# A change to a kernel

A Trainium2 kernel in Tile. Each change is traced through the code before it is run; then its result is given, and at the end why.

## The inputs

From the reference program:

~~~python
kernel_name = 'mk_xattn_ffn_d1_seqx_r2_6088c4'
~~~

The reference program's inputs, by name, type and shape:

~~~text
x: float32 [2, 2048, 512]
ctx_1024: float32 [2, 128, 512]
mask_Bx1xSxS2_fk0: float32 [2, 1, 2048, 128]
L0_xattn_wq_w: float32 [512, 512]
L0_xattn_wq_b: float32 [512]
L0_xattn_wk_w: float32 [512, 512]
L0_xattn_wk_b: float32 [512]
L0_xattn_wv_w: float32 [512, 512]
L0_xattn_wv_b: float32 [512]
L0_xattn_wo_w: float32 [512, 512]
L0_xattn_wo_b: float32 [512]
L0_ffn_w_freq_real: float32 [512, 512]
L0_ffn_w_freq_imag: float32 [512, 512]
L0_ffn_bias: float32 [512]
~~~

## The kernel

This version passes the check below.

~~~python
import math
from contextlib import ExitStack
import concourse.bass as bass
import concourse.tile as tile
from concourse import mybir
from concourse.masks import make_identity
from concourse._compat import with_exitstack
FP = mybir.dt.float32
AF = mybir.ActivationFunctionType
ALU = mybir.AluOpType
AX = mybir.AxisListType
P = 128
LN_EPS = 1e-5
MASKED = -1e9
UNIT = -MASKED
@with_exitstack
def kernel_body(
    ctx: ExitStack,
    tc: tile.TileContext,
    x: bass.AP,
    enc: bass.AP,
    mask: bass.AP,
    wq_w: bass.AP,
    wq_b: bass.AP,
    wk_w: bass.AP,
    wk_b: bass.AP,
    wv_w: bass.AP,
    wv_b: bass.AP,
    wo_w: bass.AP,
    wo_b: bass.AP,
    wf_re: bass.AP,
    wf_im: bass.AP,
    ffn_b: bass.AP,
    dft_cos: bass.AP,
    dft_sin: bass.AP,
    out: bass.AP,
):
    nc = tc.nc
    B, S, D = x.shape
    K = enc.shape[1]
    DH = 32
    H = D // DH
    NC = D // P
    NR = P // DH
    HH = H // 2
    TG = 4
    GQ = TG * P
    assert K == P and S % GQ == 0 and NC == 4 and NR == 4
    SCALE = 1.0 / math.sqrt(DH)
    const = ctx.enter_context(tc.tile_pool(name="const", bufs=1))
    big = ctx.enter_context(tc.tile_pool(name="big", bufs=1))
    work = ctx.enter_context(tc.tile_pool(name="work", bufs=2))
    small = ctx.enter_context(tc.tile_pool(name="small", bufs=4))
    ps_sc = ctx.enter_context(
        tc.tile_pool(name="ps_sc", bufs=2, space=bass.MemoryType.PSUM)
    )
    ps_tp = ctx.enter_context(
        tc.tile_pool(name="ps_tp", bufs=2, space=bass.MemoryType.PSUM)
    )
    ps_mm = ctx.enter_context(
        tc.tile_pool(name="ps_mm", bufs=2, space=bass.MemoryType.PSUM)
    )
    HD = D // 2
    HC = NC // 2
    def big_tile(tag, bufs, name):
        return big.tile([P, NC, D], FP, tag=tag, bufs=bufs, name=name)
    def chunks(rows):
        return rows.rearrange("(c p) n -> p c n", p=P)
    def const_tile(shape, name):
        return const.tile(shape, FP, tag=name, name=name)
    ident = const_tile([P, P], "ident")
    make_identity(nc, ident)
    ctx.enter_context(tc.manual_schedule())
    flip = const_tile([P, P], "flip")
    nc.vector.tensor_copy(flip, ident[:, P - 1 :: -1])
    power = const_tile([P, TG], "power")
    nc.vector.memset(power, -0.5)
    ngroups = B * S // GQ
    last = ngroups - 1
    def place(i):
        return divmod(i * GQ, S)
    rows, groups, masks = {}, {}, {}
    def load_rows(i):
        b, q0 = place(i)
        rows[i] = []
        for t in range(TG):
            xt = work.tile([P, D], FP, tag="rows", bufs=TG, name=f"rows_{i}_{t}")
            nc.sync.dma_start(xt, x[b, q0 + t * P : q0 + (t + 1) * P, :])
            rows[i].append(xt)
    def load_residual(i):
        b, q0 = place(i)
        xs = groups[i] = big_tile("x", 2, f"x_{i}")
        for t in range(TG):
            nc.sync.dma_start(xs[:, t, :], x[b, q0 + t * P : q0 + (t + 1) * P, :])
    def load_mask(i):
        b, q0 = place(i)
        mt = masks[i] = work.tile([P, TG, K], FP, tag="mask", name=f"mask_{i}")
        nc.sync.dma_start(
            mt, mask[b, 0, q0 : q0 + GQ, :].rearrange("(t p) k -> p t k", p=P)
        )
    bk = const_tile([P, NC], "bk")
    bq = const_tile([P, NC], "bq")
    wk = big_tile("qT", 2, "wk")
    wv = big_tile("qT", 2, "wv")
    wq = const_tile([P, NC, D], "wq")
    nc.scalar.dma_start(wk[:, :HC, :], chunks(wk_w[:HD, :]))
    enc_sb = []
    for b in range(B):
        e = work.tile([P, D], FP, tag="norm", bufs=3, name=f"enc_{b}")
        nc.sync.dma_start(e, enc[b])
        enc_sb.append(e)
    nc.sync.dma_start(wk[:, HC:, :], chunks(wk_w[HD:, :]))
    nc.scalar.dma_start(bk, wk_b.rearrange("(c p) -> p c", p=P))
    nc.scalar.dma_start(bq, wq_b.rearrange("(c p) -> p c", p=P))
    nc.scalar.dma_start(wq, chunks(wq_w))
    load_rows(0)
    load_mask(0)
    load_rows(1)
    nc.sync.dma_start(wv, chunks(wv_w))
    bv = const_tile([P, D], "bv")
    nc.sync.dma_start(bv, wv_b.partition_broadcast(P))
    wr = big_tile("x", 2, "wr")
    wi = big_tile("x", 2, "wi")
    row0 = const_tile([1, 2, D], "row0")
    nc.sync.dma_start(row0[:, 0, :], wf_re[0:1, :])
    nc.sync.dma_start(row0[:, 1, :], wf_im[0:1, :])
    nc.sync.dma_start(wr[:, :HC, :], chunks(wf_re[1 : HD + 1, :]))
    nc.sync.dma_start(wr[:, HC:, :], chunks(wf_re[HD:, :]))
    nc.sync.dma_start(wi[:, :HC, :], chunks(wf_im[1 : HD + 1, :]))
    nc.sync.dma_start(wi[:, HC:, :], chunks(wf_im[HD:, :]))
    dft = big_tile("pt", 6, "dft")
    nc.sync.dma_start(dft[:, :HC, :], chunks(dft_cos[HD:, :]))
    nc.sync.dma_start(dft[:, HC:, :], chunks(dft_sin[HD:, :]))
    wo = const_tile([P, NC, D], "wo")
    nc.sync.dma_start(wo, chunks(wo_w))
    bo = const_tile([P, D], "bo")
    nc.sync.dma_start(bo, wo_b.partition_broadcast(P))
    bf = const_tile([P, D], "bf")
    nc.sync.dma_start(bf, ffn_b.partition_broadcast(P))
    def transpose_rows(dst, src, name, eng):
        ps = ps_tp.tile([P, NC, P], FP, tag="tp", name=f"tp_{name}")
        for c in range(NC):
            nc.tensor.transpose(ps[:, c, :], src[:, c * P : (c + 1) * P], ident)
        if eng is nc.scalar:
            nc.scalar.copy(dst, ps)
        else:
            eng.tensor_copy(dst, ps)
    def chain(name, lhs, rhs, width=D):
        ps = ps_mm.tile([P, D], FP, tag="mm", name=name)
        for c in range(NC):
            nc.tensor.matmul(
                ps[:, :width], lhs(c), rhs(c), start=(c == 0), stop=(c == NC - 1)
            )
        return ps[:, :width]
    def statistics(xt, mv, name):
        st = small.tile([P, 6], FP, tag="st", name=f"st_{name}")
        nc.vector.bn_stats(st, xt)
        nc.vector.bn_aggr(mv, st)
    def inverse_deviations(rstd, var):
        nc.gpsimd.tensor_scalar(rstd, var, LN_EPS, None, ALU.add)
        nc.gpsimd.tensor_tensor(rstd, rstd, power[:, : rstd.shape[1]], ALU.pow)
    def normalize(dst, src, mv, rstd):
        nc.vector.tensor_scalar(
            dst, src, mv[:, 0:1], rstd, ALU.subtract, ALU.mult
        )
    rels, stats, xnTs, qTs = {}, {}, {}, {}
    def relative(i, t, eng):
        xt = rows[i][t]
        d = work.tile([P, D], FP, tag="rel", bufs=4, name=f"rel_{i}_{t}")
        eng.tensor_scalar(d, xt, xt[:, 0:1], None, ALU.subtract)
        rels.setdefault(i, []).append(d)
    def query_statistics(i, first, end):
        if first == 0:
            mv = small.tile([P, TG, 2], FP, tag="mv", name=f"mv_{i}")
            rstd = small.tile([P, TG], FP, tag="rstd", name=f"rstd_{i}")
            stats[i] = mv, rstd
        mv, rstd = stats[i]
        for t in range(first, end):
            statistics(rels[i][t], mv[:, t, :], f"a{i}_{t}")
        if i == 0:
            inverse_deviations(rstd[:, first:end], mv[:, first:end, 1])
        elif end == TG:
            inverse_deviations(rstd, mv[:, :, 1])
    def query_norm(i, t):
        mv, rstd = stats[i]
        normalize(rels[i][t], rels[i][t], mv[:, t, :], rstd[:, t : t + 1])
    def query_transposes(i, t):
        if t == 0:
            xnTs[i] = big_tile("xnT", 1, f"xnT_{i}")
        transpose_rows(
            xnTs[i][:, :, t * P : (t + 1) * P], rels[i][t], f"a{i}_{t}", nc.scalar
        )
    class Queries:
        def __init__(self, i, g):
            self.i, self.g = i, g
        def pe(self):
            i, g = self.i, self.g
            if g == 0:
                qTs[i] = big_tile("qT", 2, f"qT_{i}")
            self.ps = chain(
                f"q_{i}_{g}",
                lambda c: wq[:, c, g * P : (g + 1) * P],
                lambda c: xnTs[i][:, c, :],
            )
        def evict(self):
            nc.scalar.activation(
                qTs[self.i][:, self.g, :],
                self.ps,
                AF.Identity,
                bias=bq[:, self.g : self.g + 1],
            )
        on_vector = False
    weights = {}
    def scores(i, t):
        b = place(i)[0]
        sc = [
            ps_sc.tile([P, 2, NC, K], FP, tag="sc", name=f"sc_{i}_{t}_{hf}")
            for hf in range(2)
        ]
        for g in range(NC):
            for r in range(NR):
                rows = slice(r * DH, (r + 1) * DH)
                nc.tensor.matmul(
                    sc[r // 2][:, r % 2, g, :],
                    qTs[i][rows, g, t * P : (t + 1) * P],
                    kT[rows, g, b * K : (b + 1) * K],
                    start=True,
                    stop=True,
                )
        return sc
    class Softmax:
        def __init__(self, i, t, hf, sc):
            self.n = f"{i}_{t}_{hf}"
            self.sc = sc
            self.mrow = masks[i][:, t, :].unsqueeze(1).to_broadcast([P, HH, K])
        def masked(self):
            self.w = work.tile([P, HH, K], FP, tag="w", bufs=5, name=f"w_{self.n}")
            nc.vector.tensor_tensor(
                self.w, self.sc.rearrange("p r g k -> p (r g) k"), self.mrow, ALU.mult
            )
        def maxima(self):
            w = self.w
            nc.vector.scalar_tensor_tensor(w, w, 0.0, w, ALU.is_equal, ALU.subtract)
            self.nmax = small.tile([P, HH], FP, tag="nmax", name=f"nmax_{self.n}")
            nc.vector.tensor_reduce(self.nmax, w, AX.X, ALU.min)
            nc.vector.tensor_scalar(self.nmax, self.nmax, UNIT, None, ALU.mult)
        def exponentials(self):
            w = self.w
            self.den = small.tile([P, HH], FP, tag="den", name=f"den_{self.n}")
            for h in range(HH):
                nc.scalar.activation(
                    w[:, h, :],
                    w[:, h, :],
                    AF.Exp,
                    bias=self.nmax[:, h : h + 1],
                    scale=-UNIT,
                    accum_out=self.den[:, h : h + 1],
                )
        def divided(self):
            w = self.w
            rden = small.tile([P, HH], FP, tag="rden", name=f"rden_{self.n}")
            nc.vector.reciprocal(rden, self.den)
            nc.gpsimd.tensor_tensor(
                w, w, rden.unsqueeze(2).to_broadcast([P, HH, K]), ALU.mult
            )
    pts = {}
    def transposed_weights(i, t, first, end):
        if t == 0 and first == 0:
            pts[i] = [big_tile("pt", 6, f"pt_{i}_{g}") for g in range(NC)]
        ws = weights[i, t]
        for g in range(first, end):
            ps = ps_tp.tile([P, NR, P], FP, tag="tp", name=f"tpw_{i}_{t}_{g}")
            for r in range(NR):
                nc.tensor.transpose(
                    ps[:, r, :], ws[r // 2].w[:, (r % 2) * NC + g, :], ident
                )
            nc.scalar.copy(pts[i][g][:, :, t * P : (t + 1) * P], ps)
    cTs = {}
    def context(i, first, end):
        b = place(i)[0]
        if first == 0:
            cTs[i] = big_tile("cT", 1, f"cT_{i}")
        cT = cTs[i]
        for g in range(first, end):
            ps = ps_mm.tile([P, GQ], FP, tag="mm", name=f"c_{i}_{g}")
            for r in range(NR):
                h = g * NR + r
                nc.tensor.matmul(
                    ps[r * DH : (r + 1) * DH, :],
                    v[:, b, h * DH : (h + 1) * DH],
                    pts[i][g][:, r, :],
                    start=True,
                    stop=True,
                )
            nc.scalar.copy(cT[:, g, :], ps)
    def output_bias(i):
        xs = groups[i]
        for t in range(TG):
            nc.gpsimd.tensor_tensor(xs[:, t, :], xs[:, t, :], bo, ALU.add)
    fstats = {}
    class Project:
        def __init__(self, i, t):
            self.i, self.t = i, t
        def pe(self):
            i, t = self.i, self.t
            self.ps = chain(
                f"o_{i}_{t}",
                lambda c: cTs[i][:, c, t * P : (t + 1) * P],
                lambda c: wo[:, c, :],
            )
        def evict(self):
            xt = groups[self.i][:, self.t, :]
            nc.vector.tensor_tensor(xt, self.ps, xt, ALU.add)
        on_vector = True
    def ffn_statistics(i, t):
        n = f"f{i}_{t}"
        mv = small.tile([P, 2], FP, tag="mvf", name=f"mv_{n}")
        rstd = small.tile([P, 1], FP, tag="rstdf", name=f"rstd_{n}")
        statistics(groups[i][:, t, :], mv, n)
        inverse_deviations(rstd, mv[:, 1:2])
        fstats[i, t] = mv, rstd
    norms, nTs = {}, {}
    def ffn_norm(i, t):
        xt = groups[i][:, t, :]
        mv, rstd = fstats.pop((i, t))
        n = work.tile([P, D], FP, tag="norm", bufs=3, name=f"norm_f{i}_{t}")
        normalize(n, xt, mv, rstd)
        nc.gpsimd.tensor_tensor(xt, xt, bf, ALU.add)
        norms[i, t] = n
    def ffn_transposes(i, t):
        nTs[i, t] = work.tile([P, NC, P], FP, tag="nT", name=f"nT_{i}_{t}")
        transpose_rows(nTs[i, t], norms.pop((i, t)), f"f{i}_{t}", nc.scalar)
    class Ffn:
        def __init__(self, i, t):
            self.i, self.t = i, t
        def pe(self):
            nT = nTs.pop((self.i, self.t))
            self.ps = chain(
                f"y_{self.i}_{self.t}",
                lambda c: nT[:, c, :],
                lambda c: m_ffn[:, c, :],
            )
        def evict(self):
            b, q0 = place(self.i)
            xt = groups[self.i][:, self.t, :]
            nc.vector.tensor_tensor(xt, self.ps, xt, ALU.add)
            nc.sync.dma_start(
                out[b, q0 + self.t * P : q0 + (self.t + 1) * P, :], xt
            )
        on_vector = True
    encT = work.tile([P, NC, B * K], FP, tag="w", bufs=5, name="encT")
    kT = const_tile([P, NC, B * K], "kT")
    v = const_tile([P, B, D], "v")
    def keys():
        nc.scalar.mul(bk, bk, SCALE / UNIT)
        for b in range(B):
            transpose_rows(
                encT[:, :, b * K : (b + 1) * K], enc_sb[b], f"enc_{b}", nc.vector
            )
        for g in range(NC):
            ps = chain(
                f"k_{g}",
                lambda c: wk[:, c, g * P : (g + 1) * P],
                lambda c: encT[:, c, :],
                B * K,
            )
            nc.scalar.activation(
                kT[:, g, :], ps, AF.Identity, bias=bk[:, g : g + 1], scale=SCALE / UNIT
            )
    class Values:
        def __init__(self, b):
            self.b = b
        def pe(self):
            self.ps = chain(
                f"v_{self.b}",
                lambda c: encT[:, c, self.b * K : (self.b + 1) * K],
                lambda c: wv[:, c, :],
            )
        def evict(self):
            nc.vector.tensor_tensor(v[:, self.b, :], self.ps, bv, ALU.add)
        on_vector = True
    m_ffn = const_tile([P, NC, D], "m_ffn")
    half = big_tile("pt", 6, "half")
    cols = big.tile([P, 4, HC, HD], FP, tag="cT", bufs=1, name="cols")
    class FoldRows:
        def __init__(self, name, t, other, sign, c):
            self.name, self.t, self.other, self.sign = name, t, other, sign
            self.c = c
        def pe(self):
            t, c = self.t, self.c
            self.low = ps_mm.tile([P, D], FP, tag="mm", name=f"low_{self.name}_{c}")
            nc.tensor.matmul(
                self.low, flip, t[:, HC - 1 - c, :], start=True, stop=True
            )
        def evict(self):
            t, c = self.t, self.c
            total, high = t[:, HC - 1 - c, :], t[:, HC + c, :]
            nc.vector.tensor_tensor(total, self.low, high, ALU.add)
            if c == 0:
                nc.vector.tensor_copy(total[0:1, :], high[0:1, :])
            nc.vector.tensor_tensor(high, high, self.low, ALU.subtract)
            if c == 0:
                nc.vector.tensor_scalar(
                    high[0:1, :], row0[:, self.other, :], self.sign, None, ALU.mult
                )
        on_vector = True
    def fold_columns():
        up, down = slice(HD + 1, D), slice(HD - 1, 0, -1)
        rp, rm, ip, im = wr[:, :HC, :], wr[:, HC:, :], wi[:, :HC, :], wi[:, HC:, :]
        for k, (x1, x2, op, first) in enumerate(
            (
                (rp[:, :, up], rp[:, :, down], ALU.add, rp[:, :, HD : HD + 1]),
                (im[:, :, up], im[:, :, down], ALU.add, im[:, :, HD : HD + 1]),
                (ip[:, :, down], ip[:, :, up], ALU.subtract, rp[:, :, 0:1]),
                (rm[:, :, up], rm[:, :, down], ALU.subtract, im[:, :, 0:1]),
            )
        ):
            nc.vector.tensor_tensor(cols[:, k, :, 1:], x1, x2, op)
            nc.vector.tensor_copy(cols[:, k, :, 0:1], first)
    class Half:
        def __init__(self, what, g):
            self.what, self.g = what, g
        def pe(self):
            what, g = self.what, self.g
            self.ps = chain(
                f"half_{what}_{g}",
                lambda i: cols[
                    :,
                    2 * what + i // HC,
                    HC - 1 - i if i < HC else i - HC,
                    g * P : (g + 1) * P,
                ],
                lambda i: dft[:, i, :],
            )
        def evict(self):
            nc.scalar.copy(half[:, self.what * HC + self.g, :], self.ps)
        on_vector = False
    class FfnMatrix:
        def __init__(self, g):
            self.g = g
        def pe(self):
            g = self.g
            self.ps = chain(
                f"m_{g}",
                lambda i: half[:, i, g * P : (g + 1) * P],
                lambda i: dft[:, i, :],
            )
        def evict(self):
            nc.scalar.mul(m_ffn[:, self.g, :], self.ps, 1.0 / D)
        on_vector = False
    carried = []
    def run(job):
        job.pe()
        job.evict()
    def call(work):
        for f, *args in work:
            f(*args)
    def slot(i, t, chains, turned=None, early=(), pool=(), on_a=(), on_b=(), on_c=(), end=()):
        first, second, third = chains
        sc = scores(i, t)
        halves = weights[i, t] = [Softmax(i, t, hf, sc[hf]) for hf in range(2)]
        halves[0].masked()
        while carried:
            carried.pop(0).evict()
        call(pool)
        call(early)
        halves[0].maxima()
        def start(job):
            if job:
                job.pe()
                if not job.on_vector:
                    job.evict()
        def finish(job):
            if job and job.on_vector:
                job.evict()
        start(first)
        if turned:
            transposed_weights(*turned, 0, NC // 2)
        halves[0].exponentials()
        halves[1].masked()
        finish(first)
        call(on_a)
        halves[1].maxima()
        start(second)
        if turned:
            transposed_weights(*turned, NC // 2, NC)
        halves[1].exponentials()
        halves[0].divided()
        finish(second)
        call(on_b)
        if third:
            third.pe()
            if end:
                third.evict()
            else:
                carried.append(third)
        call(end)
        halves[1].divided()
        call(on_c)
    keys()
    for t in range(TG):
        relative(0, t, nc.vector)
        query_statistics(0, t, t + 1)
        if t > 0:
            query_norm(0, t - 1)
    query_norm(0, TG - 1)
    for t in range(TG):
        query_transposes(0, t)
        relative(1, t, nc.gpsimd)
    query_statistics(1, 0, TG)
    for t in range(TG):
        query_norm(1, t)
    folds = [
        FoldRows(name, w, other, sign, c)
        for name, w, other, sign in (("wr", wr, 1, -1.0), ("wi", wi, 0, 1.0))
        for c in range(HC)
    ]
    for g in range(NC):
        run(Queries(0, g))
        if g > 0:
            run(folds[g - 1])
    halves_of = [Half(what, g) for what in range(2) for g in range(HC)]
    m = [FfnMatrix(g) for g in range(NC)]
    none = [None] * TG
    for i in range(ngroups):
        p, pp, n, nn = i - 1, i - 2, i + 1, i + 2
        has_n, has_nn = n <= last, nn <= last
        q = [Queries(n, g) for g in range(NC)] if has_n else none
        q_nn = Queries(nn, 0) if has_nn else None
        o = [Project(p, t) for t in range(TG)] if p >= 0 else none
        f_pp = [Ffn(pp, t) for t in range(TG)] if pp >= 0 else none
        f_p = Ffn(p, 0) if p >= 0 else None
        if i == 0:
            first, second = [Values(0), Values(1), q[0]], [q[1], q[2], q[3]]
            third, fourth = halves_of[:3], [halves_of[3], m[0], q_nn]
        else:
            if i == 1:
                first, second = [m[1], m[2], q[1]], [q[2], q[3], m[3]]
            else:
                first, second = [f_pp[1], f_pp[2], q[1]], [q[2], q[3], f_pp[3]]
            third, fourth = o[:3], [o[3], f_p, q_nn]
            if not has_n:
                first, second = [f_pp[1], f_pp[2], None], [f_pp[3], o[0], None]
                third, fourth = [o[1], o[2], None], [o[3], f_p, None]
        def ahead(*work):
            return list(work) if has_nn else []
        def behind(*work):
            return list(work) if p >= 0 else []
        def before(*work):
            return list(work) if pp >= 0 else []
        call(ahead((load_rows, nn)))
        if has_n:
            load_mask(n)
        call(before((load_residual, p)))
        slot(
            i,
            0,
            first,
            turned=(p, TG - 1) if p >= 0 else None,
            early=(
                [(query_transposes, n, t) for t in range(TG)]
                if i == 0
                else before((ffn_transposes, pp, 1), (ffn_transposes, pp, 2))
            ),
            pool=ahead(*[(relative, nn, t, nc.gpsimd) for t in range(TG)]),
            on_b=before((ffn_norm, pp, 3)) + ahead((query_statistics, nn, 0, 2)),
            on_c=ahead((query_statistics, nn, 2, TG)),
            end=(
                [(run, folds[3])] if i == 0 else [(context, p, 0, 2 if has_n else NC)]
            ),
        )
        slot(
            i,
            1,
            second,
            turned=(i, 0),
            early=(behind((context, p, 2, NC)) if has_n else [])
            + before((ffn_transposes, pp, 3)),
            pool=behind((output_bias, p)) if p > 0 else [],
            on_b=([(fold_columns,)] if i == 0 else [])
            + ahead((query_norm, nn, 0), (query_norm, nn, 1)),
        )
        if i == 0:
            load_residual(0)
            nc.vector.memset(dft[0:1, HC, :], 1.0)
        slot(
            i,
            2,
            third,
            turned=(i, 1),
            early=ahead((query_transposes, nn, 0), (query_transposes, nn, 1)),
            pool=behind((output_bias, p)) if p == 0 else [],
            on_b=behind((ffn_statistics, p, 0))
            + ahead((query_norm, nn, 2), (query_norm, nn, 3))
            + behind((ffn_norm, p, 0)),
            on_c=behind((ffn_statistics, p, 1)),
        )
        if i == last:
            load_residual(last)
        slot(
            i,
            3,
            fourth,
            turned=(i, 2),
            early=ahead((query_transposes, nn, 2), (query_transposes, nn, 3))
            + behind((ffn_transposes, p, 0)),
            on_a=behind((ffn_statistics, p, 2)),
            on_b=behind((ffn_statistics, p, 3), (ffn_norm, p, 1)),
            on_c=behind((ffn_norm, p, 2)),
        )
    while carried:
        carried.pop(0).evict()
    p = last - 1
    f = [Ffn(p, t) for t in range(TG)]
    ffn_transposes(p, 1)
    ffn_transposes(p, 2)
    run(f[1])
    ffn_norm(p, 3)
    run(f[2])
    ffn_transposes(p, 3)
    output_bias(last)
    run(f[3])
    transposed_weights(last, TG - 1, 0, NC)
    context(last, 0, NC)
    o = [Project(last, t) for t in range(TG)]
    f = [Ffn(last, t) for t in range(TG)]
    for t in range(TG):
        run(o[t])
        ffn_statistics(last, t)
        ffn_norm(last, t)
        if t >= 2:
            ffn_transposes(last, t - 2)
    for t in range(TG):
        run(f[t])
        if t + 2 < TG:
            ffn_transposes(last, t + 2)
_INS = [
    "x",
    "ctx_1024",
    "mask_Bx1xSxS2_fk0",
    "L0_xattn_wq_w",
    "L0_xattn_wq_b",
    "L0_xattn_wk_w",
    "L0_xattn_wk_b",
    "L0_xattn_wv_w",
    "L0_xattn_wv_b",
    "L0_xattn_wo_w",
    "L0_xattn_wo_b",
    "L0_ffn_w_freq_real",
    "L0_ffn_w_freq_imag",
    "L0_ffn_bias",
]
def kernel(**inputs):
    import numpy as np
    import concourse.bacc as bacc
    from concourse.bass_utils import run_bass_kernel_spmd
    arrays = {f"in_{n}_dram": np.ascontiguousarray(inputs[n]) for n in _INS}
    d = arrays["in_x_dram"].shape[-1]
    turn = np.arange(d)
    angle = 2.0 * np.pi * (np.outer(turn, turn) % d) / d
    arrays["dft_cos_dram"] = np.cos(angle).astype(np.float32)
    arrays["dft_sin_dram"] = np.sin(angle).astype(np.float32)
    nc = bacc.Bacc("TRN2", target_bir_lowering=False, num_devices=1)
    args = [
        nc.dram_tensor(n, a.shape, mybir.dt.from_np(a.dtype), kind="ExternalInput").ap()
        for n, a in arrays.items()
    ]
    shape = arrays["in_x_dram"].shape
    args.append(nc.dram_tensor("out_0_dram", shape, FP, kind="ExternalOutput").ap())
    with tile.TileContext(nc) as tc:
        kernel_body(tc, *args)
    r = run_bass_kernel_spmd(nc, [arrays], core_ids=[0])
    return r.results[0]["out_0_dram"]
~~~

## The check

Each version is built for the chip and then run in the instruction-level simulator with its race detector on. The run must end, and the outputs must be finite and agree with the reference within bounds. A version can fail by a data race, a semaphore race, a deadlock, NaN or inf, wrong values, a read of memory that it has not written, or a refusal by the build. The simulator fills memory that was never written with NaN and refuses most reads of bytes that still belong to an earlier tile. Tile gives a tile its slot at its first write; tiles of one tag take their slots in the order in which the code first writes them, while other ready work may be reordered; a deadlock over slots is found when the kernel is built.

## Change 1, to the kernel above

~~~diff
--- before.py
+++ after.py
@@ -343,7 +343,9 @@
         def evict(self):
             b, q0 = place(self.i)
             xt = groups[self.i][:, self.t, :]
-            nc.vector.tensor_tensor(xt, self.ps, xt, ALU.add)
+            nc.vector.scalar_tensor_tensor(
+                xt, self.ps, 1.0 / D, xt, ALU.mult, ALU.add
+            )
             nc.sync.dma_start(
                 out[b, q0 + self.t * P : q0 + (self.t + 1) * P, :], xt
             )
@@ -415,39 +417,49 @@
                 (rm[:, :, up], rm[:, :, down], ALU.subtract, im[:, :, 0:1]),
             )
         ):
-            nc.vector.tensor_tensor(cols[:, k, :, 1:], x1, x2, op)
-            nc.vector.tensor_copy(cols[:, k, :, 0:1], first)
-    class Half:
-        def __init__(self, what, g):
-            self.what, self.g = what, g
+            nc.gpsimd.tensor_tensor(cols[:, k, :, 1:], x1, x2, op)
+            nc.gpsimd.tensor_copy(cols[:, k, :, 0:1], first)
+    class Mirrored:
+        def __init__(self, name, lhs, dst):
+            self.name, self.lhs, self.dst = name, lhs, dst
         def pe(self):
-            what, g = self.what, self.g
-            self.ps = chain(
-                f"half_{what}_{g}",
-                lambda i: cols[
-                    :,
-                    2 * what + i // HC,
-                    HC - 1 - i if i < HC else i - HC,
-                    g * P : (g + 1) * P,
-                ],
-                lambda i: dft[:, i, :],
+            ps = ps_mm.tile([P, D], FP, tag="mm", name=self.name)
+            even, self.odd = ps[:, : HD + 1], ps[:, HD + 1 :]
+            for i in range(NC):
+                nc.tensor.matmul(
+                    even if i < HC else self.odd,
+                    self.lhs(i),
+                    dft[:, i, : HD + 1] if i < HC else dft[:, i, 1:HD],
+                    start=(i % HC == 0),
+                    stop=(i % HC == HC - 1),
+                )
+            one = ps_tp.tile([P, 1], FP, tag="tp", name=f"one_{self.name}")
+            nc.tensor.matmul(one, self.lhs(HC), ident[:, 0:1], start=True, stop=True)
+            add = small.tile([P, 1], FP, tag="add", name=f"add_{self.name}")
+            nc.scalar.copy(add, one)
+            nc.scalar.activation(
+                self.dst[:, : HD + 1], even, AF.Identity, bias=add
             )
         def evict(self):
-            nc.scalar.copy(half[:, self.what * HC + self.g, :], self.ps)
-        on_vector = False
-    class FfnMatrix:
-        def __init__(self, g):
-            self.g = g
-        def pe(self):
-            g = self.g
-            self.ps = chain(
-                f"m_{g}",
-                lambda i: half[:, i, g * P : (g + 1) * P],
-                lambda i: dft[:, i, :],
-            )
-        def evict(self):
-            nc.scalar.mul(m_ffn[:, self.g, :], self.ps, 1.0 / D)
-        on_vector = False
+            low, high = self.dst[:, 1:HD], self.dst[:, D - 1 : HD : -1]
+            nc.vector.tensor_tensor(high, low, self.odd, ALU.subtract)
+            nc.vector.tensor_tensor(low, low, self.odd, ALU.add)
+        on_vector = True
+    def half_of(what, g):
+        return Mirrored(
+            f"half_{what}_{g}",
+            lambda i: cols[
+                :,
+                2 * what + i // HC,
+                HC - 1 - i if i < HC else i - HC,
+                g * P : (g + 1) * P,
+            ],
+            half[:, what * HC + g, :],
+        )
+    def m_of(g):
+        return Mirrored(
+            f"m_{g}", lambda i: half[:, i, g * P : (g + 1) * P], m_ffn[:, g, :]
+        )
     carried = []
     def run(job):
         job.pe()
@@ -517,10 +529,9 @@
     ]
     for g in range(NC):
         run(Queries(0, g))
-        if g > 0:
-            run(folds[g - 1])
-    halves_of = [Half(what, g) for what in range(2) for g in range(HC)]
-    m = [FfnMatrix(g) for g in range(NC)]
+        run(folds[g])
+    h = [half_of(what, g) for what in range(2) for g in range(HC)]
+    m = [m_of(g) for g in range(NC)]
     none = [None] * TG
     for i in range(ngroups):
         p, pp, n, nn = i - 1, i - 2, i + 1, i + 2
@@ -531,11 +542,11 @@
         f_pp = [Ffn(pp, t) for t in range(TG)] if pp >= 0 else none
         f_p = Ffn(p, 0) if p >= 0 else None
         if i == 0:
-            first, second = [Values(0), Values(1), q[0]], [q[1], q[2], q[3]]
-            third, fourth = halves_of[:3], [halves_of[3], m[0], q_nn]
+            first, second = [q[0], q[1], Values(0)], [q[2], q[3], h[0]]
+            third, fourth = [h[3], Values(1), None], [m[0], m[1], q_nn]
         else:
             if i == 1:
-                first, second = [m[1], m[2], q[1]], [q[2], q[3], m[3]]
+                first, second = [m[2], m[3], q[1]], [q[2], q[3], None]
             else:
                 first, second = [f_pp[1], f_pp[2], q[1]], [q[2], q[3], f_pp[3]]
             third, fourth = o[:3], [o[3], f_p, q_nn]
@@ -564,10 +575,9 @@
             ),
             pool=ahead(*[(relative, nn, t, nc.gpsimd) for t in range(TG)]),
             on_b=before((ffn_norm, pp, 3)) + ahead((query_statistics, nn, 0, 2)),
-            on_c=ahead((query_statistics, nn, 2, TG)),
-            end=(
-                [(run, folds[3])] if i == 0 else [(context, p, 0, 2 if has_n else NC)]
-            ),
+            on_c=ahead((query_statistics, nn, 2, TG))
+            + ([(fold_columns,)] if i == 0 else []),
+            end=behind((context, p, 0, 2 if has_n else NC)),
         )
         slot(
             i,
@@ -577,18 +587,18 @@
             early=(behind((context, p, 2, NC)) if has_n else [])
             + before((ffn_transposes, pp, 3)),
             pool=behind((output_bias, p)) if p > 0 else [],
-            on_b=([(fold_columns,)] if i == 0 else [])
-            + ahead((query_norm, nn, 0), (query_norm, nn, 1)),
+            on_b=ahead((query_norm, nn, 0), (query_norm, nn, 1)),
+            end=[(run, h[1])] if i == 0 else [],
         )
         if i == 0:
             load_residual(0)
-            nc.vector.memset(dft[0:1, HC, :], 1.0)
         slot(
             i,
             2,
             third,
             turned=(i, 1),
-            early=ahead((query_transposes, nn, 0), (query_transposes, nn, 1)),
+            early=ahead((query_transposes, nn, 0), (query_transposes, nn, 1))
+            + ([(run, h[2])] if i == 0 else []),
             pool=behind((output_bias, p)) if p == 0 else [],
             on_b=behind((ffn_statistics, p, 0))
             + ahead((query_norm, nn, 2), (query_norm, nn, 3))
~~~

### Trace

1. Hunks in order.
 - `Ffn.evict`: the vector add becomes `scalar_tensor_tensor` on PSUM `self.ps` and SBUF `xt`, with factor 1/D.
 - `fold_columns` moves to gpsimd, reading wr/wi and writing `cols`.
 - `Half` and `FfnMatrix` become `Mirrored`: one "mm" bank in two column ranges, a [P,1] tile in tag "tp", and a new small tag "add".
 - All four folds run in the `Queries(0, g)` loop.
 - Job lists for i = 0 and i = 1 are reordered: Values(0) goes to slot 0 third and Values(1) to slot 2 second, while q[0] and q[1] go first.
 - `fold_columns` moves to slot 0 `on_c`. `end` becomes empty for slot 0 of i = 0. h[1] runs at slot 1 end and h[2] in slot 2 early.
 - The memset of the sine row to 1.0 goes.

2. `Ffn.evict`: is the argument order legal, and does the scale survive? The softmax call has the form `(w, w, 0.0, w, is_equal, subtract)`, so this computes ps·(1/D) + xt. Only one tensor input is in PSUM, within the VectorE limit the Trainium skill gives in "PSUM — Partial Sum Buffer". The old factor 1/D on `m_ffn` moved here exactly once.

3. `fold_columns` on gpsimd: `up` = 257:512 and `down` = 255:0:-1 both hold 255 columns, and `cols[:, k, :, 1:]` holds 255. Every operand is SBUF. The work runs after folds 0..3 have been issued, and Tile tracks its reads of wr and wi. x_0 is first written after slot 1, so wr's slot can be released by then.

4. `Mirrored` arithmetic: `even` has 257 columns and `odd` has 255, together 512 fp32, one bank. With HC = 2 the starts are at i = 0 and i = 2, the stops at i = 1 and i = 3. Does the second start destroy `even`? It clears bits over the bank but leaves data, and the even group is complete at i = 1. At i = 3 the odd bits are set by i = 2, so it adds. Both sums survive.

5. The constant row: sine row 256 is sin(πn), about 1e-16 or zero. The removed ones row is replaced by `one`, which is `lhs(HC)`ᵀ times `ident[:, 0:1]`, the partition 0 row of chunk HC. It enters as bias on columns 0..256. `low` is 1..255 and `high` is 511..257, both 255 long. Then high = low − odd is computed before low is overwritten, matching cosine and sine symmetry. The values come out the same in both stages.

6. Space: "add" costs four small buffers, negligible growth. The "tp" tile is smaller than its slot, and PSUM stays at 4 + 2 + 2 banks. Nothing there refuses.

7. Tag "pt" has 6 buffers. `dft` holds one. In slot 1 of i = 0, pt_0_0..3 take four and `half` takes the sixth at h[0]. Group 1 writes pt_1_* from slot 1 of i = 1, after m[2] and m[3] were issued in slot 0, so dft and half can be freed. Tag "cT": `cols` is last read by h[3] in slot 2 of i = 0, and cT_0 comes in i = 1. Both tags hold.

8. Tag "qT" has 2 buffers, used by wk, wv, qT_0, qT_1 in first-write order. The weight DMAs write wk and wv. `keys()` reads wk, after which `Queries(0, 0).evict` writes qT_0 into wk's slot. Now the slots hold qT_0 and wv. Who needs the next slot? qT_1, at the first eviction of `Queries(1, 0)`, which is q[0] of i = 0.

9. When can either slot be released? qT_0 is read by `scores(0, t)` for t = 0..3, the last in slot 3. wv is read only by `Values.pe` through `lambda c: wv[:, c, :]`, for Values(0) and Values(1). In the previous order slot 0 ran Values(0) first and Values(1) second, and q[0] was third, so both wv readers were issued before qT_1 was written. The new lists are `first, second = [q[0], q[1], Values(0)], [q[2], q[3], h[0]]` and `third, fourth = [h[3], Values(1), None], ...`.

10. Slot 0 of i = 0 by hand. `start(first)`: q[0].pe fills a "mm" bank, and since `on_vector = False` its evict is issued at once on ScalarE. That activation is the first write of qT_1 and needs a slot: it must wait for Values(1)'s matmuls, or else for the slot 3 scores of group 0. ScalarE issues in queue order, so `halves[0].exponentials()` sits behind it.

11. Could PE still reach Values(1)? After q[0].pe, PE issues q[1].pe into the other "mm" bank. Values(0).pe then needs a third "mm" tile with `bufs=2`: the bank of q[0] is freed only by its eviction, which is waiting. Values(1) lies two slots further, behind Values(0) on PE. The scores of slot 3 lie behind too. So the cycle closes: qT_1's write waits for wv's release, that release waits for Values(1), and Values(1) waits on PE behind a bank held by q[0]'s unevicted result.

12. Could other ready work be moved ahead to break it? The code is under `tc.manual_schedule()`. Even with free reordering, tiles of tag "mm" are first written in code order, so Values(0) and Values(1) cannot take banks before q[0] and q[1] give theirs up. The cycle does not depend on timing.

13. Remaining places: Values(0) is now carried and evicted in slot 1 after `masked()`, h[0] is evicted at once because `end` is nonempty, and m[0] follows h[3]'s `finish`. None adds a nearer fault. `[q[2], q[3], None]` is accepted by `if third:`.

14. Weighing: arithmetic, operand legality and space close. The slot cycle on "qT" is certain on every schedule and arises at allocation, before any output exists. The forecast is a deadlock over slots found when the kernel is built, at the first write of `qT_1` in slot 0 of group 0.

Verdict before the run: it deadlocks (chance of passing: 3 in 100).

### Result

The version deadlocked.

~~~text
DeadlockException: Deadlock detected!
Tile x_0_575 (needed by I-576, InstDMACopy from kernel.py::94) is waiting for a slot of tag 'x' of pool 'big' (bufs=2); all of that tag's slots are held by wi_123, wr_122.
Tile qT_1_382 (needed by I-388, InstActivation from kernel.py::206) is waiting for a slot of tag 'qT' of pool 'big' (bufs=2); all of that tag's slots are held by qT_0_270, wv_90.
Tile v_0_430 (needed by I-431, InstMatmult from kernel.py::151) is waiting for a slot of tag 'mm' of pool 'ps_mm' (bufs=2); all of that tag's slots are held by q_1_0_383, q_1_1_404.
If the tiles on a line above must be live at the same time, raise bufs= for their tag or give some of them another tag.
  line 680, in kernel: with tile.TileContext(nc) as tc:
~~~

## Trying a fix

Steps 8 to 12 found it: `qT_1_382`, wanted by I-388 at line 206, waits behind `qT_0_270` and `wv_90`, while `v_0_430` lacks a "mm" bank beside `q_1_0_383` and `q_1_1_404`. Both `Values` jobs must precede q[0]; h[0] can take the slot 2 place.

~~~diff
--- before.py
+++ after.py
@@ -543,6 +543,6 @@
         f_p = Ffn(p, 0) if p >= 0 else None
         if i == 0:
-            first, second = [q[0], q[1], Values(0)], [q[2], q[3], h[0]]
-            third, fourth = [h[3], Values(1), None], [m[0], m[1], q_nn]
+            first, second = [Values(0), Values(1), q[0]], [q[1], q[2], q[3]]
+            third, fourth = [h[3], h[0], None], [m[0], m[1], q_nn]
         else:
             if i == 1:
~~~

Both readers of `wv` are issued before `qT_1` is written, so its slot is freed. All four queries still finish before slot 2 writes `xnT_2` into the single "xnT" buffer, and h[0] finishes before m[0]. q[0] is now carried into slot 1, holding one "mm" bank. `x_0` should then follow `fold_columns`. The remaining risk is the untested mirrored arithmetic and its split bank, which the deadlock hid; both recount correctly. Chance of passing: 88 in 100.

The patched version passed the check.

The pass confirms that the cycle is gone and that `x_0` gets its slot. It also covers the `Mirrored` arithmetic as one whole; no hunk was tested alone, nor was the patched version run on a chip. The patch cures the fault and gives up the early q[0] and q[1]. "Both `Values` jobs must precede q[0]" is too strong: `[Values(0), q[0], Values(1)]` would leave `Values(1).pe` a free bank.

## Why change 1 failed

A tile's first write waits until its tag has a released slot, and tiles of one tag take their slots in code order. The last reader of the old tile must therefore be reachable without anything that the waiting write holds back. Before the change, slot 0 issued both `Values` jobs ahead of `q[0]`, so `wv` could be released before the first write of `qT_1`.

On a chip. The build stops while the instructions are being ordered, so no program exists and nothing reaches a chip.

The trace in hindsight. The forecast was right, and steps 8 to 11 decided it. Steps 12 and 14 claim too much: "Even with free reordering" and "certain on every schedule" are argued only for the release of `wv`. The other slot of `qT` is released by the scores of slot 3, which write `sc` tiles and need no `mm` bank, so what keeps them back is the queue order under `manual_schedule()`. Step 3 closed tag `x` on order alone ("can be released by then"). That order holds, but the trace did not follow the cycle on to `x_0`, a third waiter in the message: `fold_columns`, the last reader of `wr` and `wi`, is queued on gpsimd behind `halves[0].divided()`, whose exponentials likely stand behind the stuck eviction. The failing run never reached the `Mirrored` arithmetic of steps 4 and 5; the patched version keeps that code and passed.

To carry over. When jobs are reordered, list for each tag the old tiles whose slots the next first write can take, and check that the last reader of at least one of them can be reached. That reader must not need a slot or a result that the waiting write holds back. Under a manual schedule it must also not stand in a queue behind the waiting write or behind work that depends on it.
